# A change to a kernel

A Trainium2 kernel in raw Bass. Each change is traced through the code before it is run; then its result is given, and at the end why.

## The inputs

From the reference program:

~~~python
kernel_name = 'mk_gps_d2_gnn_r64_6ef481'
~~~

The reference program's inputs, by name, type and shape:

~~~text
x: float32 [128, 512]
src: int32 [2048]
dst: int32 [2048]
edge_weight: float32 [2048]
L0_gnn_W_gcn: float32 [2, 512, 512]
L0_gnn_b_gcn: float32 [2, 512]
L0_gnn_W_mlp: float32 [2, 512, 512]
L0_gnn_b_mlp: float32 [2, 512]
L0_mix_Wq: float32 [512, 512]
L0_mix_Wkv: float32 [1024, 512]
L0_ffn_Wg: float32 [512, 8]
L0_ffn_W1: float32 [8, 512, 1024]
L0_ffn_b1: float32 [8, 1024]
L0_ffn_W2: float32 [8, 1024, 512]
L0_ffn_b2: float32 [8, 512]
L1_gnn_W: float32 [512, 512]
L1_gnn_b: float32 [512]
L1_gnn_diffusion_weights: float32 [4]
L1_mix_W_qkv: float32 [512, 1536]
L1_mix_W_out: float32 [512, 512]
L1_mix_b_out: float32 [512]
L1_ffn_gate_w: float32 [512, 16]
L1_ffn_routing_bias: float32 [16]
L1_ffn_w1: float32 [16, 512, 1365]
L1_ffn_w2: float32 [16, 512, 1365]
L1_ffn_w3: float32 [16, 1365, 512]
L1_ffn_sw1: float32 [512, 1365]
L1_ffn_sw2: float32 [512, 1365]
L1_ffn_sw3: float32 [1365, 512]
~~~

## The kernel

This version passes the check below. Parts that the changes do not touch are left out, as marked.

~~~python
import numpy as np
import concourse.bass as bass
from concourse import mybir
ALU = mybir.AluOpType
ACT = mybir.ActivationFunctionType
AX_X = mybir.AxisListType.X
F32 = mybir.dt.float32
F32R = mybir.dt.float32r
I32 = mybir.dt.int32
P = 128
D = 512
KT = D // P
EDGES = 2048
ET = EDGES // P
EQ = 4
HEADS = 8
DH = D // HEADS
PAIRS = HEADS // 2
PW = 2 * (DH + 1)
E0 = 8
F0 = 1024
TOP0 = max(P * 2 // E0, 1)
EG = P // TOP0
GROUPS = E0 // EG
CHUNKS0 = F0 // D
E1 = 16
K1 = 4
F1 = 1365
NE = E1 + 1
CHUNK = [(0, 512), (512, 512), (1024, F1 - 1024)]
NC = len(CHUNK)
FT = -(-F1 // P)
REST = F1 - (FT - 1) * P
DOWN = [(0, 3), (3, 3), (6, 3), (9, 2)]
HT_CHUNK = [(0, 4), (4, 4), (8, 3)]
UNITS = 2 * KT + len(DOWN)
PAIRS_N = 6
SLOT = 3 * D
LN_EPS = 1e-5
ATT_EPS = 1e-6
LEAK = 0.01
TINY = 1e-37
def even(n):
    return n + n % 2
def up32(n):
    return -(-n // 32) * 32
def gps_kernel(nc, x, src, dst, edge_weight, gcn_w, gcn_b, mlp_w, mlp_b, wq, wkv, wg0, w1_0, b1_0, w2_0, b2_0,
               gnn_w, gnn_b, diffusion, wqkv, wout, bout, gate_w, gate_b, w1, w2, w3, sw1, sw2, sw3, out):
    base = up32(nc.sbuf_base)
    size_a = 2 * EG * KT * D * 4
    at_a = base
    size_up = up32(F1 * 4)
    size_pair = 2 * SLOT * 4
    at_b = at_a + size_a
    size_b = size_a
    at_c = at_b + size_b
    size_c = 4 * KT * D * 4
    at_d = at_c + size_c
    def place(name, shape, dt, at):
        return nc.alloc_sbuf_tensor_at(name, shape, dt, offset=at)
    class Cursor:
        def __init__(self, at):
            self.at = at
        def __call__(self, name, shape, dt=F32):
            t = place(name, shape, dt, self.at)
            self.at += up32(int(np.prod(shape[1:])) * 4)
            return t
# ... lines 68 to 80 left out
    c = Cursor(at_a)
    w1_raw = [c(f"w1_raw{k}", [P, F1]) for k in range(KT)]
    w2_raw = [c(f"w2_raw{k}", [P, F1]) for k in range(KT)]
    at_late = c.at
    wq_sb = c("wq_sb", [P, KT, D])
    wout_sb = c("wout_sb", [P, KT, D])
    c = Cursor(at_b)
    w3_raw = [c(f"w3_raw{u}", [P, n, D]) for u, (_, n) in enumerate(DOWN)]
    pair_at = [c.at + size_pair * i for i in range(3)] + [at_c, at_c + size_pair, at_late]
    s_hi = [place(f"s_hi{i}", [P, SLOT], F32R, at) for i, at in enumerate(pair_at)]
    s_lo = [place(f"s_lo{i}", [P, SLOT], F32R, at + SLOT * 4) for i, at in enumerate(pair_at)]
    c = Cursor(at_c)
    wT_sb = c("wT_sb", [P, KT, 3 * D])
    gcn_b_row = c("gcn_b_row", [1, 2, D])
    mlp_b_row = c("mlp_b_row", [1, 2, D])
    c = Cursor(at_c)
    wk_sb = c("wk_sb", [P, KT, D])
    wv_sb = c("wv_sb", [P, KT, D])
    gnn_w_sb = c("gnn_w_sb", [P, KT, D])
    l1_rows = Cursor(c.at)
    b1_rows = c("b1_rows", [EG, GROUPS, F0])
    gnn_b_row = l1_rows("gnn_b_row", [1, D])
# ... lines 103 to 144 left out
    weights1 = d("weights1", [P, 1 + E1])
    recip = d("recip", [P, HEADS])
    rank_t = [d(f"rank_t{i}", [P, E1, E1]) for i in range(2)]
    at_e = d.at
    h = d("h", [P, FT * P])
    act_a = d("act_a", [P, F1])
    hT_hi = d("hT_hi", [P, FT, P], F32R)
    hT_lo = d("hT_lo", [P, FT, P], F32R)
    e = Cursor(at_e)
    q_phi = e("q_phi", [P, PAIRS, P])
    k_phi = e("k_phi", [P, D])
    v_aug = e("v_aug", [P, HEADS, DH + 1])
    kv_diag = e("kv_diag", [P, PAIRS, PW])
    neg_q = e("neg_q", [P, D])
# ... lines 159 to 179 left out
    ps = nc.alloc_psum_tensor("ps", [P, 8, 512], F32)
    def bank(i):
        return ps[:, i, :]
    def tiles(i):
        return ps[:, i, :].rearrange("p (t n) -> p t n", t=KT)
    def row_of(i):
        return ps[:, i:i + NC, :].rearrange("p b n -> p (b n)")[:, 0:F1]
    def poly_bank(k):
        return bank(6 - k % 2)[:, 3 * P:4 * P]
    def sem(name):
        return nc.alloc_semaphore(name)
# ... lines 191 to 200 left out
    ld_up = [[sem(f"ld_w{w}_{k}") for k in range(KT)] for w in (1, 2)]
    ld_down = [sem(f"ld_w3_{u}") for u in range(len(DOWN))]
# ... lines 203 to 226 left out
    gnn1_ps, mixT_ps, mixT_ready, wout_ps = sem("gnn1_ps"), sem("mixT_ps"), sem("mixT_ready"), sem("wout_ps")
    x_hi_ready, x_lo_ready = sem("x_hi_ready"), sem("x_lo_ready")
    gate1_ps, negmax1_ready, exp1_ready, weights_ready = sem("gate1_ps"), sem("negmax1_ready"), sem("exp1_ready"), sem("weights_ready")
    hi_ready, lo_ready, used, pads = sem("hi_ready"), sem("lo_ready"), sem("used"), sem("pads")
    act_ready, h_ready = sem("act_ready"), sem("h_ready")
    hT_ps, hT_hi_ready, hT_lo_ready = sem("hT_ps"), sem("hT_hi_ready"), sem("hT_lo_ready")
    out_ready, out_stored = sem("out_ready"), sem("out_stored")
    N_CONSTS = 7
    RANK_STEPS = 4
    def by_tile(w):
        return w.rearrange("(t p) n -> p t n", p=P)
    def row(v):
        return v.rearrange("(a n) -> a n", a=1)
    w1_0_v = w1_0.rearrange("e (t p) f -> t p e f", p=P)
    w2_0_v = w2_0.rearrange("e (t p) h -> t p e h", p=P)
    def unit_w1(e, k):
        return k if isinstance(e, int) and e == 0 else UNITS * e - KT + k
    def unit_w2(e, k):
        if isinstance(e, int) and e in (0, NE - 1):
            return unit_w1(e, KT + k)
        return UNITS * e - KT + 2 * KT + k
    def unit_w3(e, u):
        if isinstance(e, int) and e >= NE - 2:
            return UNITS * (NE - 1) - KT + KT * (e - NE + 4) + u
        return UNITS * e + UNITS + u
    def pair_of_w1(e, k):
        return (k if isinstance(e, int) and e == 0 else k - KT) % PAIRS_N
    def pair_of_w2(e, k):
        if isinstance(e, int) and e in (0, NE - 1):
            return pair_of_w1(e, KT + k)
        return (k + KT) % PAIRS_N
    def pair_of_w3(e, u):
        if isinstance(e, int) and e >= NE - 2:
            return (KT * (e - NE + 3) + u) % PAIRS_N
        return u % PAIRS_N
    block = nc.Block()
    with block as blk:
        @blk.sync
        def _(sp):
            for t, v in ((src_i, src), (dst_i, dst), (ew, edge_weight)):
                sp.dma_start(t[:], v.rearrange("(p t) -> p t", t=ET)).then_inc(ld_edges, 16)
# ... lines 268 to 274 left out
            def load_w1(g, r, t):
                sp.dma_start(tile_w1[r][:, t], w1_0_v[t, :, bass.ds(EG * g, EG), D * r:D * r + D]).then_inc(ld_u1[r][t], 16)
            def load_w2(g, r, t):
                sp.dma_start(tile_w2[r][:, t], w2_0_v[KT * r + t, :, bass.ds(EG * g, EG), :]).then_inc(ld_u2[r][t], 16)
# ... lines 279 to 299 left out
            def load_qkv(i, dst):
                sp.dma_start(dst[:], by_tile(wqkv[:, D * i:D * i + D])).then_inc(ld_qkv[i], 16)
# ... lines 302 to 313 left out
            sp.dma_start(wout_sb[:], by_tile(wout)).then_inc(ld_wout, 16)
            def load_up(raw, landed, w, k):
                sp.dma_start(raw[k][:], w[P * k:P * k + P, :]).then_inc(landed[k], 16)
            def load_down(w, u):
                t0, n = DOWN[u]
                full = n - 1 if t0 + n == FT else n
                sp.dma_start(w3_raw[u][:, 0:full], by_tile(w[P * t0:P * (t0 + full), :])).then_inc(ld_down[u], 16)
                if full < n:
                    lo, most = P * (t0 + full), REST // 16 * 16
                    sp.dma_start(w3_raw[u][0:most, full], w[lo:lo + most, :]).then_inc(ld_down[u], 16)
                    sp.dma_start(w3_raw[u][most:REST, full], w[lo + most:lo + REST, :]).then_inc(ld_down[u], 16)
            def one(w, i):
                return w[bass.ds(i, 1)].rearrange("a r n -> (a r) n")
            def next_w1(e):
                for k in range(KT):
                    sp.wait_ge(lo_ready, unit_w1(e - 1, k) + 1)
                    load_up(w1_raw, ld_up[0], one(w1, e - 1), k)
            def next_w2(e):
                for k in range(KT):
                    sp.wait_ge(lo_ready, unit_w2(e - 1, k) + 1)
                    load_up(w2_raw, ld_up[1], one(w2, e - 1), k)
            def next_w3(e):
                for u in range(len(DOWN)):
                    sp.wait_ge(lo_ready, unit_w3(e - 1, u) + 1)
                    load_down(one(w3, e - 1), u)
            for k in range(KT):
                load_up(w1_raw, ld_up[0], sw1, k)
            for k in range(KT):
                load_up(w2_raw, ld_up[1], sw2, k)
            sp.wait_ge(w1_used[1], KT * GROUPS)
            sp.dma_start(gnn_b_row[:], row(gnn_b)).then_inc(ld_l1_rows, 16)
            sp.dma_start(bout_row[:], row(bout)).then_inc(ld_l1_rows, 16)
            sp.wait_ge(w2_used[1], KT * GROUPS)
            for u in range(len(DOWN)):
                if u == len(DOWN) - 1:
                    sp.wait_ge(pads, 1)
                load_down(sw3, u)
            next_w1(1)
            next_w2(1)
            next_w1(2)
            next_w3(1)
            next_w2(2)
            with sp.Fori(3, NE - 1) as e:
                next_w1(e)
                next_w3(e - 1)
                next_w2(e)
            next_w1(NE - 1)
            next_w2(NE - 1)
            next_w3(NE - 2)
            next_w3(NE - 1)
            sp.wait_ge(out_ready, 1)
            sp.dma_start(out, xn[:]).then_inc(out_stored, 16)
            sp.wait_ge(out_stored, 16)
        @blk.gpsimd
        def _(pool):
            pg = nc.gpsimd
            n = [0]
            def then(ins):
                n[0] += 1
                ins.then_inc(pool_seq, 1)
                pool.wait_ge(pool_seq, n[0])
            pg.iota(iota[:], [[1, P]], base=0, channel_multiplier=0, allow_small_or_imprecise_dtypes=True).then_inc(consts, 1)
            pg.memset(neg_half[:], -0.5).then_inc(consts, 1)
            then(pg.memset(ident[:], 0.0))
            pg.affine_select(out=ident[:], in_=ident[:], compare_op=ALU.not_equal, fill=1.0, base=0,
                             pattern=[[-1, P]], channel_multiplier=1).then_inc(consts, 1)
            pg.memset(ones[:], 1.0).then_inc(consts, 1)
            then(pg.memset(below[:], 1.0))
            pg.affine_select(out=below[:], in_=below[:], compare_op=ALU.is_gt, fill=0.0, base=0,
                             pattern=[[-1, P]], channel_multiplier=1).then_inc(consts, 1)
            then(pg.memset(below16[:], 1.0))
            pg.affine_select(out=below16[:], in_=below16[:], compare_op=ALU.is_gt, fill=0.0, base=0,
                             pattern=[[1, E1], [-1, E1]], channel_multiplier=0).then_inc(consts, 1)
            then(pg.memset(group_rows[:], 0.0))
            v = group_rows[:].rearrange("p (j t) -> p j t", j=EG)
            pg.affine_select(out=v, in_=v, compare_op=ALU.not_equal, fill=1.0, base=0,
                             pattern=[[-1, EG], [0, TOP0]], channel_multiplier=1).then_inc(consts, 1)
            def rsqrt_var(l):
                pool.wait_ge(var_ready, l + 1)
                pg.tensor_tensor(rstd[:], var_eps[:], neg_half[:], ALU.pow).then_inc(rstd_ready, 1)
            pool.wait_ge(consts, 2)
            rsqrt_var(0)
            pool.wait_ge(deg_ready, 1)
            pg.tensor_tensor(deg[:, 1:2], deg[:, 0:1], neg_half[:], ALU.pow).then_inc(dinv_ready, 1)
            rsqrt_var(1)
            rsqrt_var(2)
            def clear_pads(pairs):
                for i in pairs:
                    pg.memset(s_hi[i][:, F1:even(F1)].bitcast(F32), 0.0).then_inc(pads, 1)
                    pg.memset(s_lo[i][:, F1:even(F1)].bitcast(F32), 0.0).then_inc(pads, 1)
            pool.wait_ge(ffn0_ps, GROUPS)
            pg.memset(w3_raw[-1][:, DOWN[-1][1] - 1], 0.0).then_inc(pads, 1)
            clear_pads(range(3))
            pool.wait_ge(gnn1_ps, 1)
            clear_pads(range(3, 5))
            rsqrt_var(3)
            pool.wait_ge(wout_ps, 1)
            clear_pads(range(5, PAIRS_N))
        @blk.scalar
        def _(act):
            a = nc.scalar
            act.dma_start(gcn_b_row[:], gcn_b.rearrange("(a l) n -> a l n", a=1)).then_inc(ld_rows, 16)
            act.dma_start(mlp_b_row[:], mlp_b.rearrange("(a l) n -> a l n", a=1)).then_inc(ld_rows, 16)
            act.dma_start(gate0_w[:], by_tile(wg0)).then_inc(ld_small, 16)
# ... lines 418 to 420 left out
            def copy_wT(i):
                act.wait_ge(wT_ps, i + 1)
                a.copy(wT_sb[:, i % KT, D * (i // KT):D * (i // KT) + D], bank(2 + i % 2)).then_inc(wT_ready, 1)
            def exp_q(l):
                act.wait_ge(negq_ready, l + 1)
                a.activation(neg_q[:], neg_q[:], ACT.Exp).then_inc(expq_ready, 1)
            def exp_k(l):
                act.wait_ge(negk_ready, l + 1)
                a.activation(neg_k[:], neg_k[:], ACT.Exp).then_inc(expk_ready, 1)
            def copy_v(l):
                act.wait_ge(v_ps, l + 1)
                a.copy(v_aug[:, :, 0:DH], bank(4).rearrange("p (h v) -> p h v", h=HEADS)).then_inc(v_ready, 1)
            def copy_ah(i):
                act.wait_ge(ah_ps, i + 1)
                a.copy(ahT[:], tiles(1)).then_inc(ah_ready, 1)
            def copy_gcn(layer):
                act.wait_ge(gcn_ps, layer + 1)
                a.copy(gcnT[:], tiles(7)).then_inc(gcn_ready, 1)
            def leaked(layer):
                act.wait_ge(mlp_ps, layer + 1)
                if layer == 0:
                    act.wait_ge(qphi_ready, 1)
                else:
                    act.wait_ge(gnn_ready, 1)
                a.mul(leak[:], bank(0), LEAK).then_inc(leak_ready, 1)
            for i in range(KT):
                copy_wT(i)
            act.wait_ge(xnT_ps, 1)
            a.copy(xnT[:], tiles(0)).then_inc(xnT_ready, 1)
            for i in range(KT, 3 * KT):
                copy_wT(i)
# ... lines 452 to 463 left out
            with act.Fori(0, GROUPS) as g:
                act.wait_ge(gather_ps, g + 1)
                a.copy(exT[:], tiles(1)).then_inc(exT_ready, 1)
                for r in range(CHUNKS0):
                    act.wait_ge(w1_used[r], KT * g + KT)
                    a.activation(mid[:], bank(3 + r), ACT.Gelu).then_inc(mid_ready, 1)
                act.wait_ge(w2_used[1], KT * g + KT)
                a.copy(unit_out[:], bank(2)).then_inc(unit_ready, 1)
            def hi_up(g, pair, raw, landed, e):
                act.wait_ge(landed, 16 * (e + 1))
                if not (isinstance(g, int) and g < PAIRS_N):
                    act.wait_ge(used, g - PAIRS_N + 1)
                a.copy(s_hi[pair][:, 0:F1], raw[:]).then_inc(hi_ready, 1)
            def hi_w1(e, k):
                hi_up(unit_w1(e, k), pair_of_w1(e, k), w1_raw[k], ld_up[0][k], e)
            def hi_w2(e, k):
                hi_up(unit_w2(e, k), pair_of_w2(e, k), w2_raw[k], ld_up[1][k], e)
            def hi_w3(e, u):
                t0, n = DOWN[u]
                act.wait_ge(ld_down[u], (48 if t0 + n == FT else 16) * (e + 1))
                act.wait_ge(used, unit_w3(e, u) - PAIRS_N + 1)
                a.copy(s_hi[pair_of_w3(e, u)][:, 0:n * D], w3_raw[u][:].rearrange("p t n -> p (t n)")).then_inc(hi_ready, 1)
            def silu(e):
                act.wait_ge(used, unit_w1(e, KT - 1) + 1)
                if not (isinstance(e, int) and e == 0):
                    act.wait_ge(h_ready, e)
                a.activation(act_a[:], row_of(0), ACT.Silu).then_inc(act_ready, 1)
            def hT_to_hi(e, c):
                act.wait_ge(hT_ps, NC * e + c + 1)
                t0, n = HT_CHUNK[c]
                a.copy(hT_hi[:, t0:t0 + n], tiles(NC + c)[:, 0:n]).then_inc(hT_hi_ready, 1)
            copy_ah(2)
            act.wait_ge(ffn0_ps, GROUPS)
            hi_w1(0, 0)
            exp_k(1)
            hi_w1(0, 1)
            copy_v(1)
# ... lines 501 to 507 left out
            act.wait_ge(xnT_ps, 4)
            a.copy(xT_hi[:], tiles(4)).then_inc(x_hi_ready, 1)
            hi_w2(0, 2)
            hi_w2(0, 3)
            act.wait_ge(negmax1_ready, 1)
            a.activation(weights1[:, 1:1 + E1], logits1[:], ACT.Exp, bias=small[:, 0:1]).then_inc(exp1_ready, 1)
            def body(e):
                for k in range(KT):
                    hi_w1(e, k)
                    if k == 1 and isinstance(e, int) and e == 1:
                        silu(0)
                hi_w3(e - 1, 0)
                hi_w3(e - 1, 1)
                hi_w3(e - 1, 2)
                hT_to_hi(e - 1, 0)
                hi_w3(e - 1, 3)
                hT_to_hi(e - 1, 1)
                hi_w2(e, 0)
                hT_to_hi(e - 1, 2)
                hi_w2(e, 1)
                silu(e)
                hi_w2(e, 2)
                hi_w2(e, 3)
            body(1)
            with act.Fori(2, NE - 1) as e:
                body(e)
            last = NE - 1
            for k in range(KT):
                hi_w1(last, k)
            hi_w2(last, 0)
            hi_w2(last, 1)
            hi_w2(last, 2)
            hT_to_hi(last - 1, 0)
            hi_w2(last, 3)
            hT_to_hi(last - 1, 1)
            hi_w3(last - 1, 0)
            hT_to_hi(last - 1, 2)
            hi_w3(last - 1, 1)
            silu(last)
            hi_w3(last - 1, 2)
            hi_w3(last - 1, 3)
            for u in range(len(DOWN)):
                hi_w3(last, u)
            for c, u in ((0, 1), (1, 2), (2, 3)):
                act.wait_ge(used, unit_w3(last - 1, u) + 1)
                hT_to_hi(last, c)
        @blk.vector
        def _(dve):
            v = nc.vector
            n_seq = [0]
            def then(ins):
                n_seq[0] += 1
                ins.then_inc(seq, 1)
                dve.wait_ge(seq, n_seq[0])
            def variance(x_in):
                then(v.bn_stats(stats[:], x_in[:]))
                then(v.bn_aggr(mean_var[:], stats[:]))
                v.tensor_scalar(var_eps[:], mean_var[:, 1:2], LN_EPS, None, ALU.add).then_inc(var_ready, 1)
            def normalise(l, x_in):
                dve.wait_ge(rstd_ready, l + 1)
                v.tensor_scalar(xn[:], x_in[:], mean_var[:, 0:1], rstd[:], ALU.subtract, ALU.mult).then_inc(xn_ready, 1)
            def layernorm(l, x_in):
                variance(x_in)
                normalise(l, x_in)
            def copy_xnT(l, i):
                dve.wait_ge(xnT_ps, l + 1)
                v.tensor_copy(xnT[:], tiles(i)).then_inc(xnT_ready, 1)
            def negative(ready, i, neg, done):
                dve.wait_ge(*ready)
                v.tensor_scalar(neg[:], bank(i), 0.0, None, ALU.min).then_inc(done, 1)
            def phi(z, ready, i, neg, done):
                dve.wait_ge(*ready)
                v.scalar_tensor_tensor(z, bank(i), 0.0, neg[:], ALU.max, ALU.add).then_inc(done, 1)
            def negative_q(l):
                negative((q_ps, l + 1), 2, neg_q, negq_ready)
            def phi_q(l):
                phi(q_phi[:].rearrange("p a n -> p (a n)"), (expq_ready, l + 1), 2, neg_q, qphi_ready)
            def negative_k(l):
                negative((k_ps, l + 1), 3, neg_k, negk_ready)
            def phi_k(l):
                phi(k_phi[:], (expk_ready, l + 1), 3, neg_k, kphi_ready)
            def keep_diagonal(l):
                dve.wait_ge(kv_ps, l + 1)
                kv = ps[:, 5:7, 0:2 * PW].rearrange("p b (i c) -> p b i c", i=2)
                own = kv_diag[:].rearrange("p (b i) c -> p b i c", i=2)
                for half in range(2):
                    rows, cols = slice(DH * half, DH * half + DH), slice(PW // 2 * half, PW // 2 * half + PW // 2)
                    last = v.tensor_copy(own[rows, :, :, cols], kv[rows, :, :, cols])
                last.then_inc(kv_ready, 1)
            def attended(l):
                dve.wait_ge(att_ps, l + 1)
                o = ps[:, 3:5, 0:2 * PW].rearrange("p b (h c) -> p b h c", h=HEADS // 2)
                r = recip[:].rearrange("p (b h) -> p b h", b=2)
                then(v.tensor_scalar(r, o[:, :, :, DH], ATT_EPS, None, ALU.add))
                then(v.reciprocal(recip[:], recip[:]))
                v.tensor_tensor(mix[:].rearrange("p (b h c) -> p b h c", b=2, c=DH), o[:, :, :, 0:DH],
                                r.unsqueeze(3).to_broadcast([P, 2, HEADS // 2, DH]), ALU.mult).then_inc(mix_ready, 1)
            def leaky(layer):
                dve.wait_ge(leak_ready, layer + 1)
                v.tensor_tensor(gnn[:], bank(0), leak[:], ALU.max).then_inc(gnn_ready, 1)
            def lo_up(g, pair, raw):
                dve.wait_ge(hi_ready, g + 1)
                v.tensor_tensor(s_lo[pair][:, 0:F1], raw[:], s_hi[pair][:, 0:F1].bitcast(F32), ALU.subtract).then_inc(lo_ready, 1)
            def lo_w1(e, k):
                lo_up(unit_w1(e, k), pair_of_w1(e, k), w1_raw[k])
            def lo_w2(e, k):
                lo_up(unit_w2(e, k), pair_of_w2(e, k), w2_raw[k])
            def lo_w3(e, u):
                n = DOWN[u][1] * D
                dve.wait_ge(hi_ready, unit_w3(e, u) + 1)
                pair = pair_of_w3(e, u)
                v.tensor_tensor(s_lo[pair][:, 0:n], w3_raw[u][:].rearrange("p t n -> p (t n)"),
                                s_hi[pair][:, 0:n].bitcast(F32), ALU.subtract).then_inc(lo_ready, 1)
            def fill_attention():
                v.memset(kv_diag[:], 0.0)
                v.memset(v_aug[:, :, DH:DH + 1], 1.0)
            fill_attention()
# ... lines 625 to 633 left out
                def of_edge(t):
                    return t[:, EQ * q:EQ * q + EQ].bitcast(F32).unsqueeze(2).to_broadcast([P, EQ, P])
# ... lines 636 to 661 left out
            def power(k):
                dve.wait_ge(poly_ps, k)
                v.tensor_copy(poly_a[:, k], poly_bank(k)).then_inc(poly_ready, 1)
                dve.wait_ge(poly_ready, k + 1)
                then(v.scalar_tensor_tensor(polyT[:], poly_a[:, k], diff_w[:, k:k + 1], polyT[:], ALU.mult, ALU.add))
# ... lines 667 to 701 left out
            with dve.Fori(0, GROUPS) as g:
                steps = [0]
                def then_next(ins):
                    steps[0] += 1
                    ins.then_inc(rank_seq, 1)
                    dve.wait_ge(rank_seq, RANK_STEPS * g + steps[0])
# ... lines 708 to 721 left out
                for r in range(CHUNKS0):
                    dve.wait_ge(midT_ps, CHUNKS0 * g + r + 1)
                    v.tensor_copy(midT[:], tiles(5)).then_inc(midT_ready, 1)
            dve.wait_ge(ffn0_ps, GROUPS)
            then(v.tensor_copy(x2[:], bank(7)))
# ... lines 727 to 739 left out
            dve.wait_ge(mixT_ps, 1)
            v.tensor_copy(mixT[:], tiles(0)).then_inc(mixT_ready, 1)
            lo_w1(0, 2)
            lo_w1(0, 3)
# ... lines 744 to 747 left out
            dve.wait_ge(x_hi_ready, 1)
            v.tensor_tensor(xT_lo[:], tiles(4), xT_hi[:].bitcast(F32), ALU.subtract).then_inc(x_lo_ready, 1)
            copy_xnT(3, 4)
            def gated(e):
                dve.wait_ge(act_ready, e + 1)
                dve.wait_ge(used, unit_w2(e, KT - 1) + 1)
                if not (isinstance(e, int) and e == 0):
                    dve.wait_ge(hT_ps, NC * e)
                v.scalar_tensor_tensor(h[:, 0:F1], act_a[:], weights1[:, bass.ds(e, 1)], row_of(NC),
                                       ALU.mult, ALU.mult).then_inc(h_ready, 1)
            def hT_to_lo(e, c):
                dve.wait_ge(hT_hi_ready, NC * e + c + 1)
                t0, n = HT_CHUNK[c]
                v.tensor_tensor(hT_lo[:, t0:t0 + n], tiles(NC + c)[:, 0:n], hT_hi[:, t0:t0 + n].bitcast(F32),
                                ALU.subtract).then_inc(hT_lo_ready, 1)
            def router_max():
                dve.wait_ge(gate1_ps, 1)
                then(v.tensor_copy(logits1[:], bank(7)[:, 0:E1]))
                then(v.reduce_max(small[:, 2:3], logits1[:], AX_X))
                v.tensor_scalar(small[:, 0:1], small[:, 2:3], -1.0, None, ALU.mult).then_inc(negmax1_ready, 1)
# ... lines 768 to 787 left out
            def body(e):
                for k in range(KT):
                    lo_w1(e, k)
                gated(e - 1)
                lo_w3(e - 1, 0)
                lo_w3(e - 1, 1)
                hT_to_lo(e - 1, 0)
                lo_w3(e - 1, 2)
                hT_to_lo(e - 1, 1)
                lo_w3(e - 1, 3)
                hT_to_lo(e - 1, 2)
                for k in range(KT):
                    lo_w2(e, k)
            body(1)
            with dve.Fori(2, NE - 1) as e:
                body(e)
            last = NE - 1
            for k in range(KT):
                lo_w1(last, k)
            gated(last - 1)
            lo_w2(last, 0)
            lo_w2(last, 1)
            hT_to_lo(last - 1, 0)
            lo_w2(last, 2)
            hT_to_lo(last - 1, 1)
            lo_w2(last, 3)
            hT_to_lo(last - 1, 2)
            for u in range(len(DOWN)):
                lo_w3(last - 1, u)
            lo_w3(last, 0)
            gated(last)
            for u in range(1, len(DOWN)):
                lo_w3(last, u)
            for c in range(NC):
                hT_to_lo(last, c)
            dve.wait_ge(used, unit_w3(last, len(DOWN) - 1) + 1)
            v.tensor_tensor(xn[:], bank(6), x3[:], ALU.add).then_inc(out_ready, 1)
        @blk.tensor
        def _(pe):
            t_ = nc.tensor
            mm = t_.matmul
            def transpose_x(l, i):
                pe.wait_ge(xn_ready, l + 1)
                for k in range(KT):
                    last = t_.transpose(tiles(i)[:, k], xn[:, P * k:P * k + P], ident[:])
                last.then_inc(xnT_ps, 1)
            def project_q(w, ms=range(KT)):
                for m in ms:
                    for k in range(KT):
                        last = mm(tiles(2)[:, m], w[:, k, P * m:P * m + P], xnT[:, k], start=(k == 0), stop=(k == KT - 1))
                if KT - 1 in ms:
                    last.then_inc(q_ps, 1)
            def project_kv(i, done, w, ks=range(KT)):
                for k in ks:
                    last = mm(bank(i), xnT[:, k], w[:, k], start=(k == 0), stop=(k == KT - 1))
                if KT - 1 in ks:
                    last.then_inc(done, 1)
            def keys_values(l):
                pe.wait_ge(kphi_ready, l + 1)
                pe.wait_ge(v_ready, l + 1)
                for p in range(PAIRS):
                    last = mm(ps[:, 5 + p // 2, PW * (p % 2):PW * (p % 2) + PW], k_phi[:, P * p:P * p + P],
                              v_aug[:, 2 * p:2 * p + 2].rearrange("p h c -> p (h c)"), start=True, stop=True)
                last.then_inc(kv_ps, 1)
            def attend(l):
                pe.wait_ge(kv_ready, l + 1)
                pe.wait_ge(qphi_ready, l + 1)
                for p in range(PAIRS):
                    last = mm(ps[:, 3 + p // 2, PW * (p % 2):PW * (p % 2) + PW], q_phi[:, p], kv_diag[:, p], start=True, stop=True)
                last.then_inc(att_ps, 1)
            def neighbours(rows, adj):
                for k in range(KT):
                    last = mm(tiles(1)[:, k], rows[:, P * k:P * k + P], adj[:], start=True, stop=True)
                last.then_inc(ah_ps, 1)
# ... lines 862 to 874 left out
            def count_edges(q):
                pe.wait_ge(hot_ready, q + 1)
                for t in range(EQ):
                    last = mm(bank(7)[:, 0:3 * P], hot_src[q % 2][:, t], hot_dst[q % 2][:, t].rearrange("p a n -> p (a n)"),
                              start=(q == 0 and t == 0), stop=(q == ET // EQ - 1 and t == EQ - 1))
                last.then_inc(hot_used, 1)
            def power(k):
                pe.wait_ge(poly_ready, k)
                if k == 1:
                    last = t_.transpose(poly_bank(1), poly_a[:, 0], ident[:])
                elif k < 4:
                    last = mm(poly_bank(k), poly_a[:, 0], poly_a[:, k - 1], start=True, stop=True)
                else:
                    last = mm(poly_bank(4)[0:1, :], ones[:, 0:1], polyT[:], start=True, stop=True)
                last.then_inc(poly_ps, 1)
            def gcn_product(layer):
                pe.wait_ge(ld_rows, 32)
                pe.wait_ge(ld_gcn[layer], 16)
                pe.wait_ge(ah_ready, layer + 1)
                for m in range(KT):
                    mm(tiles(7)[:, m], gcn_b_row[:, layer, P * m:P * m + P], ones[0:1, :], start=True, stop=False)
                    for k in range(KT):
                        last = mm(tiles(7)[:, m], gcn_w_sb[layer][:, k, P * m:P * m + P], ahT[:, k],
                                  start=False, stop=(k == KT - 1))
                last.then_inc(gcn_ps, 1)
            def mlp_product(layer):
                pe.wait_ge(ld_mlp[layer], 16)
                mm(bank(0), ones[0:1, :], mlp_b_row[:, layer], start=True, stop=False)
                pe.wait_ge(gcn_ready, layer + 1)
                for k in range(KT):
                    last = mm(bank(0), gcnT[:, k], mlp_w_sb[layer][:, k], start=False, stop=(k == KT - 1))
                last.then_inc(mlp_ps, 1)
            def keep_warm(steps, i):
                for _ in range(steps):
                    mm(tiles(i), ident[:], ones[:].unsqueeze(1).to_broadcast([P, KT, P]), start=True, stop=True)
# ... lines 910 to 967 left out
            with pe.Fori(0, GROUPS) as g:
# ... lines 969 to 1000 left out
                pe.wait_ge(scatter_ready, g + 1)
                mm(bank(7), scatter[:], unit_out[:], start=False, stop=True, skip_group_check=True).then_inc(ffn0_ps, 1)
            transpose_x(2, 0)
            pe.wait_ge(poly_ready, 4)
# ... lines 1005 to 1032 left out
            transpose_x(3, 4)
            def up(g, pair, i, k):
                pe.wait_ge(lo_ready, g + 1)
                hi, lo = s_hi[pair], s_lo[pair]
                for c0, n in CHUNK:
                    for w in (hi, lo):
                        mm(bank(i + c0 // D)[:, 0:even(n)], xT_hi[:, k], w[:, c0:c0 + even(n)], start=(k == 0 and w is hi), stop=False)
                if isinstance(g, int) and g == 0:
                    pe.wait_ge(x_lo_ready, 1)
                for c0, n in CHUNK:
                    last = mm(bank(i + c0 // D)[:, 0:even(n)], xT_lo[:, k], hi[:, c0:c0 + even(n)], start=False, stop=(k == KT - 1))
                last.then_inc(used, 1)
            def up_w1(e, k):
                if k == 0 and not (isinstance(e, int) and e == 0):
                    pe.wait_ge(act_ready, e)
                up(unit_w1(e, k), pair_of_w1(e, k), 0, k)
            def up_w2(e, k):
                if k == 0 and not (isinstance(e, int) and e == 0):
                    pe.wait_ge(hT_lo_ready, NC * e)
                up(unit_w2(e, k), pair_of_w2(e, k), NC, k)
            def transpose_h(e, c):
                pe.wait_ge(h_ready, e + 1)
                t0, n = HT_CHUNK[c]
                for t in range(n):
                    last = t_.transpose(tiles(NC + c)[:, t], h[:, P * (t0 + t):P * (t0 + t) + P], ident[:])
                last.then_inc(hT_ps, 1)
            def down(e, u):
                pe.wait_ge(lo_ready, unit_w3(e, u) + 1)
                pair = pair_of_w3(e, u)
                t0, n = DOWN[u]
                for i in range(n):
                    t = t0 + i
                    if u == 0 and i == 0 or t % KT == 0:
                        pe.wait_ge(hT_lo_ready, NC * e + t // KT + 1)
                    rows = REST if t == FT - 1 else P
                    for a, w in ((hT_hi, s_hi), (hT_hi, s_lo), (hT_lo, s_hi)):
                        first = isinstance(e, int) and e == 0 and t == 0 and a is hT_hi and w is s_hi
                        final = isinstance(e, int) and e == NE - 1 and t == FT - 1 and a is hT_lo
                        last = mm(bank(6), a[0:rows, t], w[pair][0:rows, D * i:D * i + D], start=first, stop=final)
                last.then_inc(used, 1)
            pe.wait_ge(pads, 2 * PAIRS_N + 1)
            pe.wait_ge(x_hi_ready, 1)
            for k in range(KT):
                up_w1(0, k)
                if k == 1:
                    pe.wait_ge(xnT_ready, 4)
                    for j in range(KT):
                        mm(bank(7)[:, 0:E1], xnT[:, j], gate1_w[:, j], start=(j == 0), stop=False)
                    mm(bank(7)[:, 0:E1], ones[0:1, :], gate1_b[:], start=False, stop=True).then_inc(gate1_ps, 1)
            for k in range(KT):
                up_w2(0, k)
            def body(e):
                up_w1(e, 0)
                up_w1(e, 1)
                transpose_h(e - 1, 0)
                up_w1(e, 2)
                transpose_h(e - 1, 1)
                up_w1(e, 3)
                transpose_h(e - 1, 2)
                for u in range(len(DOWN)):
                    down(e - 1, u)
                for k in range(KT):
                    up_w2(e, k)
            body(1)
            with pe.Fori(2, NE - 1) as e:
                body(e)
            last_e = NE - 1
            up_w1(last_e, 0)
            up_w1(last_e, 1)
            transpose_h(last_e - 1, 0)
            up_w1(last_e, 2)
            transpose_h(last_e - 1, 1)
            up_w1(last_e, 3)
            transpose_h(last_e - 1, 2)
            for k in range(KT):
                up_w2(last_e, k)
            down(last_e - 1, 0)
            down(last_e - 1, 1)
            transpose_h(last_e, 0)
            down(last_e - 1, 2)
            transpose_h(last_e, 1)
            down(last_e - 1, 3)
            transpose_h(last_e, 2)
            for u in range(len(DOWN)):
                down(last_e, u)
_INS = ["x", "src", "dst", "edge_weight", "L0_gnn_W_gcn", "L0_gnn_b_gcn", "L0_gnn_W_mlp", "L0_gnn_b_mlp",
        "L0_mix_Wq", "L0_mix_Wkv", "L0_ffn_Wg", "L0_ffn_W1", "L0_ffn_b1", "L0_ffn_W2", "L0_ffn_b2", "L1_gnn_W",
        "L1_gnn_b", "L1_gnn_diffusion_weights", "L1_mix_W_qkv", "L1_mix_W_out", "L1_mix_b_out", "L1_ffn_gate_w",
        "L1_ffn_routing_bias", "L1_ffn_w1", "L1_ffn_w2", "L1_ffn_w3", "L1_ffn_sw1", "L1_ffn_sw2", "L1_ffn_sw3"]
def kernel(**inputs):
    import concourse.bacc as bacc
    from concourse.bass_utils import run_bass_kernel_spmd
    nc = bacc.Bacc("TRN2", target_bir_lowering=False, num_devices=1)
    arrays, args = {}, []
    for name in _INS:
        a = np.ascontiguousarray(inputs[name])
        arrays[f"in_{name}"] = a
        args.append(nc.dram_tensor(f"in_{name}", a.shape, mybir.dt.from_np(a.dtype), kind="ExternalInput").ap())
    args.append(nc.dram_tensor("out_x", (P, D), F32, kind="ExternalOutput").ap())
    gps_kernel(nc, *args)
    r = run_bass_kernel_spmd(nc, [arrays], core_ids=[0])
    return r.results[0]["out_x"]
~~~

## The check

Each version is built for the chip and then run in the instruction-level simulator with its race detector on. The run must end, and the outputs must be finite and agree with the reference within bounds. A version can fail by a data race, a semaphore race, a deadlock, NaN or inf, wrong values, a read of memory that it has not written, or a refusal by the build. The simulator fills memory that was never written with NaN and refuses most reads of bytes that still belong to an earlier tile. The race detector takes semaphore waits and drains, with what follows from them, as order. Queue order serves between TensorE's matmuls and transposes, except in the row-tile case below; on another engine it does not order a compute instruction's write after an earlier compute instruction's read, whatever the distance. It also counts as data races, when nothing orders them, two engines on one PSUM bank and 32-partition quadrant, reads included; two matmuls from different row tiles of one tiling mode into one bank and quadrant; and two Pool instructions in which different Q7 cores both read or both write the same 16 partitions, the cores being counted from each operand's start partition. A wait on an engine's compute instruction covers its earlier compute instructions. Most reads of SBUF or PSUM bytes last written under another tensor's name are refused, padding included.

## Change 1, to the kernel above

~~~diff
--- before.py
+++ after.py
@@ -33,7 +33,8 @@
 REST = F1 - (FT - 1) * P
 DOWN = [(0, 3), (3, 3), (6, 3), (9, 2)]
 HT_CHUNK = [(0, 4), (4, 4), (8, 3)]
-UNITS = 2 * KT + len(DOWN)
+STAGED = len(DOWN) - 1
+UNITS = 2 * KT + STAGED
 PAIRS_N = 6
 SLOT = 3 * D
 LN_EPS = 1e-5
@@ -86,7 +87,7 @@
     wout_sb = c("wout_sb", [P, KT, D])
     c = Cursor(at_b)
     w3_raw = [c(f"w3_raw{u}", [P, n, D]) for u, (_, n) in enumerate(DOWN)]
-    pair_at = [c.at + size_pair * i for i in range(3)] + [at_c, at_c + size_pair, at_late]
+    pair_at = [at_c, at_c + size_pair, at_late] + [c.at + size_pair * i for i in range(3)]
     s_hi = [place(f"s_hi{i}", [P, SLOT], F32R, at) for i, at in enumerate(pair_at)]
     s_lo = [place(f"s_lo{i}", [P, SLOT], F32R, at + SLOT * 4) for i, at in enumerate(pair_at)]
     c = Cursor(at_c)
@@ -148,8 +149,9 @@
     at_e = d.at
     h = d("h", [P, FT * P])
     act_a = d("act_a", [P, F1])
-    hT_hi = d("hT_hi", [P, FT, P], F32R)
-    hT_lo = d("hT_lo", [P, FT, P], F32R)
+    hT_hi = d("hT_hi", [P, DOWN[-1][0], P], F32R)
+    hT_lo = d("hT_lo", [P, DOWN[-1][0], P], F32R)
+    hT = d("hT", [P, DOWN[-1][1], P])
     e = Cursor(at_e)
     q_phi = e("q_phi", [P, PAIRS, P])
     k_phi = e("k_phi", [P, D])
@@ -230,6 +232,7 @@
     hi_ready, lo_ready, used, pads = sem("hi_ready"), sem("lo_ready"), sem("used"), sem("pads")
     act_ready, h_ready = sem("act_ready"), sem("h_ready")
     hT_ps, hT_hi_ready, hT_lo_ready = sem("hT_ps"), sem("hT_hi_ready"), sem("hT_lo_ready")
+    hT_ready, raw_used = sem("hT_ready"), sem("raw_used")
     out_ready, out_stored = sem("out_ready"), sem("out_stored")
     N_CONSTS = 7
     RANK_STEPS = 4
@@ -240,25 +243,30 @@
     w1_0_v = w1_0.rearrange("e (t p) f -> t p e f", p=P)
     w2_0_v = w2_0.rearrange("e (t p) h -> t p e h", p=P)
     def unit_w1(e, k):
-        return k if isinstance(e, int) and e == 0 else UNITS * e - KT + k
+        return k if isinstance(e, int) and e == 0 else UNITS * e - STAGED + k
     def unit_w2(e, k):
         if isinstance(e, int) and e in (0, NE - 1):
             return unit_w1(e, KT + k)
-        return UNITS * e - KT + 2 * KT + k
+        return UNITS * e - STAGED + KT + STAGED + k
     def unit_w3(e, u):
         if isinstance(e, int) and e >= NE - 2:
-            return UNITS * (NE - 1) - KT + KT * (e - NE + 4) + u
-        return UNITS * e + UNITS + u
-    def pair_of_w1(e, k):
-        return (k if isinstance(e, int) and e == 0 else k - KT) % PAIRS_N
-    def pair_of_w2(e, k):
+            return unit_w1(NE - 1, 2 * KT + STAGED * (e - NE + 2) + u)
+        return UNITS * e + UNITS - STAGED + KT + u
+    def place_w1(e, k):
+        return (STAGED + k) % UNITS if isinstance(e, int) and e == 0 else k
+    def place_w2(e, k):
         if isinstance(e, int) and e in (0, NE - 1):
-            return pair_of_w1(e, KT + k)
-        return (k + KT) % PAIRS_N
-    def pair_of_w3(e, u):
+            return place_w1(e, KT + k)
+        return KT + STAGED + k
+    def place_w3(e, u):
         if isinstance(e, int) and e >= NE - 2:
-            return (KT * (e - NE + 3) + u) % PAIRS_N
-        return u % PAIRS_N
+            return (2 * KT + STAGED * (e - NE + 2) + u) % UNITS
+        return KT + u
+    def pair_at_place(place):
+        return place % PAIRS_N
+    def since_last_use(place):
+        before = [n for n in range(1, UNITS + 1) if pair_at_place((place - n) % UNITS) == pair_at_place(place)]
+        return before[0]
     block = nc.Block()
     with block as blk:
         @blk.sync
@@ -328,14 +336,17 @@
                 for k in range(KT):
                     sp.wait_ge(lo_ready, unit_w1(e - 1, k) + 1)
                     load_up(w1_raw, ld_up[0], one(w1, e - 1), k)
-            def next_w2(e):
-                for k in range(KT):
+            def next_w2(e, ks=range(KT)):
+                for k in ks:
                     sp.wait_ge(lo_ready, unit_w2(e - 1, k) + 1)
                     load_up(w2_raw, ld_up[1], one(w2, e - 1), k)
             def next_w3(e):
-                for u in range(len(DOWN)):
+                for u in range(STAGED):
                     sp.wait_ge(lo_ready, unit_w3(e - 1, u) + 1)
                     load_down(one(w3, e - 1), u)
+            def next_w3_raw(e):
+                sp.wait_ge(raw_used, e)
+                load_down(one(w3, e - 1), STAGED)
             for k in range(KT):
                 load_up(w1_raw, ld_up[0], sw1, k)
             for k in range(KT):
@@ -345,22 +356,26 @@
             sp.dma_start(bout_row[:], row(bout)).then_inc(ld_l1_rows, 16)
             sp.wait_ge(w2_used[1], KT * GROUPS)
             for u in range(len(DOWN)):
-                if u == len(DOWN) - 1:
-                    sp.wait_ge(pads, 1)
                 load_down(sw3, u)
             next_w1(1)
             next_w2(1)
             next_w1(2)
             next_w3(1)
-            next_w2(2)
+            next_w2(2, range(KT // 2))
+            next_w3_raw(1)
+            next_w2(2, range(KT // 2, KT))
             with sp.Fori(3, NE - 1) as e:
                 next_w1(e)
                 next_w3(e - 1)
-                next_w2(e)
+                next_w2(e, range(KT // 2))
+                next_w3_raw(e - 1)
+                next_w2(e, range(KT // 2, KT))
             next_w1(NE - 1)
             next_w2(NE - 1)
             next_w3(NE - 2)
+            next_w3_raw(NE - 2)
             next_w3(NE - 1)
+            next_w3_raw(NE - 1)
             sp.wait_ge(out_ready, 1)
             sp.dma_start(out, xn[:]).then_inc(out_stored, 16)
             sp.wait_ge(out_stored, 16)
@@ -402,13 +417,12 @@
                     pg.memset(s_hi[i][:, F1:even(F1)].bitcast(F32), 0.0).then_inc(pads, 1)
                     pg.memset(s_lo[i][:, F1:even(F1)].bitcast(F32), 0.0).then_inc(pads, 1)
             pool.wait_ge(ffn0_ps, GROUPS)
-            pg.memset(w3_raw[-1][:, DOWN[-1][1] - 1], 0.0).then_inc(pads, 1)
-            clear_pads(range(3))
+            clear_pads((3, 4, 5))
             pool.wait_ge(gnn1_ps, 1)
-            clear_pads(range(3, 5))
+            clear_pads((0, 1))
             rsqrt_var(3)
             pool.wait_ge(wout_ps, 1)
-            clear_pads(range(5, PAIRS_N))
+            clear_pads((2,))
         @blk.scalar
         def _(act):
             a = nc.scalar
@@ -469,20 +483,23 @@
                     a.activation(mid[:], bank(3 + r), ACT.Gelu).then_inc(mid_ready, 1)
                 act.wait_ge(w2_used[1], KT * g + KT)
                 a.copy(unit_out[:], bank(2)).then_inc(unit_ready, 1)
-            def hi_up(g, pair, raw, landed, e):
+            def pair_free(g, place):
+                since = since_last_use(place)
+                if not (isinstance(g, int) and g < since):
+                    act.wait_ge(used, g - since + 1)
+            def hi_up(g, place, raw, landed, e):
                 act.wait_ge(landed, 16 * (e + 1))
-                if not (isinstance(g, int) and g < PAIRS_N):
-                    act.wait_ge(used, g - PAIRS_N + 1)
-                a.copy(s_hi[pair][:, 0:F1], raw[:]).then_inc(hi_ready, 1)
+                pair_free(g, place)
+                a.copy(s_hi[pair_at_place(place)][:, 0:F1], raw[:]).then_inc(hi_ready, 1)
             def hi_w1(e, k):
-                hi_up(unit_w1(e, k), pair_of_w1(e, k), w1_raw[k], ld_up[0][k], e)
+                hi_up(unit_w1(e, k), place_w1(e, k), w1_raw[k], ld_up[0][k], e)
             def hi_w2(e, k):
-                hi_up(unit_w2(e, k), pair_of_w2(e, k), w2_raw[k], ld_up[1][k], e)
+                hi_up(unit_w2(e, k), place_w2(e, k), w2_raw[k], ld_up[1][k], e)
             def hi_w3(e, u):
-                t0, n = DOWN[u]
-                act.wait_ge(ld_down[u], (48 if t0 + n == FT else 16) * (e + 1))
-                act.wait_ge(used, unit_w3(e, u) - PAIRS_N + 1)
-                a.copy(s_hi[pair_of_w3(e, u)][:, 0:n * D], w3_raw[u][:].rearrange("p t n -> p (t n)")).then_inc(hi_ready, 1)
+                n = DOWN[u][1]
+                act.wait_ge(ld_down[u], 16 * (e + 1))
+                pair_free(unit_w3(e, u), place_w3(e, u))
+                a.copy(s_hi[pair_at_place(place_w3(e, u))][:, 0:n * D], w3_raw[u][:].rearrange("p t n -> p (t n)")).then_inc(hi_ready, 1)
             def silu(e):
                 act.wait_ge(used, unit_w1(e, KT - 1) + 1)
                 if not (isinstance(e, int) and e == 0):
@@ -491,7 +508,10 @@
             def hT_to_hi(e, c):
                 act.wait_ge(hT_ps, NC * e + c + 1)
                 t0, n = HT_CHUNK[c]
-                a.copy(hT_hi[:, t0:t0 + n], tiles(NC + c)[:, 0:n]).then_inc(hT_hi_ready, 1)
+                split = min(n, DOWN[-1][0] - t0)
+                a.copy(hT_hi[:, t0:t0 + split], tiles(NC + c)[:, 0:split]).then_inc(hT_hi_ready, 1)
+                if split < n:
+                    a.copy(hT[:], tiles(NC + c)[:, split:n]).then_inc(hT_ready, 1)
             copy_ah(2)
             act.wait_ge(ffn0_ps, GROUPS)
             hi_w1(0, 0)
@@ -520,7 +540,6 @@
                 hi_w3(e - 1, 1)
                 hi_w3(e - 1, 2)
                 hT_to_hi(e - 1, 0)
-                hi_w3(e - 1, 3)
                 hT_to_hi(e - 1, 1)
                 hi_w2(e, 0)
                 hT_to_hi(e - 1, 2)
@@ -545,12 +564,13 @@
             hi_w3(last - 1, 1)
             silu(last)
             hi_w3(last - 1, 2)
-            hi_w3(last - 1, 3)
-            for u in range(len(DOWN)):
+            for u in range(STAGED):
                 hi_w3(last, u)
-            for c, u in ((0, 1), (1, 2), (2, 3)):
+            for c, u in ((0, 1), (1, 2)):
                 act.wait_ge(used, unit_w3(last - 1, u) + 1)
                 hT_to_hi(last, c)
+            act.wait_ge(raw_used, NE - 1)
+            hT_to_hi(last, 2)
         @blk.vector
         def _(dve):
             v = nc.vector
@@ -605,17 +625,18 @@
             def leaky(layer):
                 dve.wait_ge(leak_ready, layer + 1)
                 v.tensor_tensor(gnn[:], bank(0), leak[:], ALU.max).then_inc(gnn_ready, 1)
-            def lo_up(g, pair, raw):
+            def lo_up(g, place, raw):
                 dve.wait_ge(hi_ready, g + 1)
+                pair = pair_at_place(place)
                 v.tensor_tensor(s_lo[pair][:, 0:F1], raw[:], s_hi[pair][:, 0:F1].bitcast(F32), ALU.subtract).then_inc(lo_ready, 1)
             def lo_w1(e, k):
-                lo_up(unit_w1(e, k), pair_of_w1(e, k), w1_raw[k])
+                lo_up(unit_w1(e, k), place_w1(e, k), w1_raw[k])
             def lo_w2(e, k):
-                lo_up(unit_w2(e, k), pair_of_w2(e, k), w2_raw[k])
+                lo_up(unit_w2(e, k), place_w2(e, k), w2_raw[k])
             def lo_w3(e, u):
                 n = DOWN[u][1] * D
                 dve.wait_ge(hi_ready, unit_w3(e, u) + 1)
-                pair = pair_of_w3(e, u)
+                pair = pair_at_place(place_w3(e, u))
                 v.tensor_tensor(s_lo[pair][:, 0:n], w3_raw[u][:].rearrange("p t n -> p (t n)"),
                                 s_hi[pair][:, 0:n].bitcast(F32), ALU.subtract).then_inc(lo_ready, 1)
             def fill_attention():
@@ -758,6 +779,7 @@
             def hT_to_lo(e, c):
                 dve.wait_ge(hT_hi_ready, NC * e + c + 1)
                 t0, n = HT_CHUNK[c]
+                n = min(n, DOWN[-1][0] - t0)
                 v.tensor_tensor(hT_lo[:, t0:t0 + n], tiles(NC + c)[:, 0:n], hT_hi[:, t0:t0 + n].bitcast(F32),
                                 ALU.subtract).then_inc(hT_lo_ready, 1)
             def router_max():
@@ -794,7 +816,6 @@
                 hT_to_lo(e - 1, 0)
                 lo_w3(e - 1, 2)
                 hT_to_lo(e - 1, 1)
-                lo_w3(e - 1, 3)
                 hT_to_lo(e - 1, 2)
                 for k in range(KT):
                     lo_w2(e, k)
@@ -812,15 +833,15 @@
             hT_to_lo(last - 1, 1)
             lo_w2(last, 3)
             hT_to_lo(last - 1, 2)
-            for u in range(len(DOWN)):
+            for u in range(STAGED):
                 lo_w3(last - 1, u)
             lo_w3(last, 0)
             gated(last)
-            for u in range(1, len(DOWN)):
+            for u in range(1, STAGED):
                 lo_w3(last, u)
             for c in range(NC):
                 hT_to_lo(last, c)
-            dve.wait_ge(used, unit_w3(last, len(DOWN) - 1) + 1)
+            dve.wait_ge(raw_used, NE)
             v.tensor_tensor(xn[:], bank(6), x3[:], ALU.add).then_inc(out_ready, 1)
         @blk.tensor
         def _(pe):
@@ -1045,11 +1066,12 @@
             def up_w1(e, k):
                 if k == 0 and not (isinstance(e, int) and e == 0):
                     pe.wait_ge(act_ready, e)
-                up(unit_w1(e, k), pair_of_w1(e, k), 0, k)
+                up(unit_w1(e, k), pair_at_place(place_w1(e, k)), 0, k)
             def up_w2(e, k):
                 if k == 0 and not (isinstance(e, int) and e == 0):
                     pe.wait_ge(hT_lo_ready, NC * e)
-                up(unit_w2(e, k), pair_of_w2(e, k), NC, k)
+                    pe.wait_ge(hT_ready, e)
+                up(unit_w2(e, k), pair_at_place(place_w2(e, k)), NC, k)
             def transpose_h(e, c):
                 pe.wait_ge(h_ready, e + 1)
                 t0, n = HT_CHUNK[c]
@@ -1058,19 +1080,26 @@
                 last.then_inc(hT_ps, 1)
             def down(e, u):
                 pe.wait_ge(lo_ready, unit_w3(e, u) + 1)
-                pair = pair_of_w3(e, u)
+                pair = pair_at_place(place_w3(e, u))
                 t0, n = DOWN[u]
                 for i in range(n):
                     t = t0 + i
                     if u == 0 and i == 0 or t % KT == 0:
                         pe.wait_ge(hT_lo_ready, NC * e + t // KT + 1)
-                    rows = REST if t == FT - 1 else P
                     for a, w in ((hT_hi, s_hi), (hT_hi, s_lo), (hT_lo, s_hi)):
                         first = isinstance(e, int) and e == 0 and t == 0 and a is hT_hi and w is s_hi
-                        final = isinstance(e, int) and e == NE - 1 and t == FT - 1 and a is hT_lo
-                        last = mm(bank(6), a[0:rows, t], w[pair][0:rows, D * i:D * i + D], start=first, stop=final)
+                        last = mm(bank(6), a[:, t], w[pair][:, D * i:D * i + D], start=first, stop=False)
                 last.then_inc(used, 1)
-            pe.wait_ge(pads, 2 * PAIRS_N + 1)
+            def down_raw(e):
+                pe.wait_ge(ld_down[STAGED], 48 * (e + 1))
+                pe.wait_ge(hT_ready, e + 1)
+                t0, n = DOWN[STAGED]
+                for i in range(n):
+                    rows = REST if t0 + i == FT - 1 else P
+                    final = isinstance(e, int) and e == NE - 1 and i == n - 1
+                    last = mm(bank(6), hT[0:rows, i], w3_raw[STAGED][0:rows, i], start=False, stop=final)
+                last.then_inc(raw_used, 1)
+            pe.wait_ge(pads, 2 * PAIRS_N)
             pe.wait_ge(x_hi_ready, 1)
             for k in range(KT):
                 up_w1(0, k)
@@ -1089,8 +1118,9 @@
                 transpose_h(e - 1, 1)
                 up_w1(e, 3)
                 transpose_h(e - 1, 2)
-                for u in range(len(DOWN)):
+                for u in range(STAGED):
                     down(e - 1, u)
+                down_raw(e - 1)
                 for k in range(KT):
                     up_w2(e, k)
             body(1)
@@ -1111,10 +1141,11 @@
             transpose_h(last_e, 0)
             down(last_e - 1, 2)
             transpose_h(last_e, 1)
-            down(last_e - 1, 3)
+            down_raw(last_e - 1)
             transpose_h(last_e, 2)
-            for u in range(len(DOWN)):
+            for u in range(STAGED):
                 down(last_e, u)
+            down_raw(last_e)
 _INS = ["x", "src", "dst", "edge_weight", "L0_gnn_W_gcn", "L0_gnn_b_gcn", "L0_gnn_W_mlp", "L0_gnn_b_mlp",
         "L0_mix_Wq", "L0_mix_Wkv", "L0_ffn_Wg", "L0_ffn_W1", "L0_ffn_b1", "L0_ffn_W2", "L0_ffn_b2", "L1_gnn_W",
         "L1_gnn_b", "L1_gnn_diffusion_weights", "L1_mix_W_qkv", "L1_mix_W_out", "L1_mix_b_out", "L1_ffn_gate_w",
~~~

### Trace

1. The diff, in order.
- Constants: STAGED=3, UNITS=2*4+3=11.
- `pair_at`: pairs 0,1 go to at_c, pair 2 to at_late, pairs 3..5 to region B.
- `hT_hi`, `hT_lo` shrink to 9 tiles; new F32 `hT` [P,2,P].
- New semaphores `hT_ready`, `raw_used`.
- New unit, place and pair arithmetic; `since_last_use`.
- SP: w3 unit 3 loads through `next_w3_raw`; the `pads` wait goes.
- Pool: the memset of `w3_raw[-1]` goes; pad order changes.
- ACT: `pair_free`; `hT_to_hi` splits chunk 2 into two copies; `hi_w3(.,3)` goes; the tail waits on `raw_used`.
- DVE: `hT_to_lo` is clipped to tile 8; the final wait is `raw_used` 17.
- PE: `down` covers u=0..2; `down_raw` uses `hT` and `w3_raw[3]` in fp32 into bank 6; `up_w2` also waits `hT_ready`; `pads` wait is 12.

2. Do the unit numbers follow the queues? e=0: w1 0..3, w2 4..7. Body 1: w1 8..11, w3(0) 12..14, w2(1) 15..18. Body 15: w1 162..165, w3(14) 166..168, w2 169..172. Tail: w1 173..176, w2 177..180, w3(15) 181..183, w3(16) 184..186. PE, DVE and ACT each take the units in that order, so `used`, `hi_ready` and `lo_ready` count correctly.

3. Does place equal (unit-8) mod 11? Unit 0 gives 3, unit 7 gives 10, unit 8 gives 0, unit 177 gives 4, unit 181 gives 8, unit 184 gives 0. All match the functions. Pairs over places 0..10 are 0,1,2,3,4,5,0,1,2,3,4. `since_last_use` is 5 for places 0..4, 11 for place 5, 6 for places 6..10. Unit 6 (place 9, pair 3) waits `used` 1, and unit 0 had pair 3. Unit 8 (pair 0) waits `used` 4, and unit 3 had pair 0. Unit 13 (pair 5) waits `used` 3, and unit 2 had pair 5. Reuse of the staging pairs is closed.

4. Does the new address order put an early unit on live bytes? Units 0,1,2 take pairs 3,4,5 in region B; units 3,4 take at_c and its neighbour; unit 5 takes at_late. Those are the addresses the same units had before. Pool clears (3,4,5) after `ffn0_ps`, (0,1) after `gnn1_ps`, (2) after `wout_ps`: the same addresses behind the same waits. The increments total 6*2=12, and PE waits for `2 * PAIRS_N` = 12.

5. Does the missing memset leave an unwritten read? `down_raw` takes `w3_raw[STAGED][0:rows, i]`, rows=128 for tile 9 and 85 for tile 10. `load_down` writes tile 9 in full, then rows 0:80 and 80:85 of tile 10, three DMAs, 48 per expert. PE waits `48 * (e + 1)`. Rows 85..127 are no longer read by anyone. The first load still waits `w2_used[1]`, like its three siblings. Closed.

6. Can `w3_raw[3]` be reloaded under its reader? `next_w3_raw(e)` waits `raw_used` >= e, which `down_raw(e-1)` raises from its last matmul. Expert 1 waits 1, expert 16 waits 16. Matmuls complete in program order by the Trainium skill's TensorE page, so both tiles have been read. Closed.

7. `hT` storage: hT_hi 4608 + hT_lo 4608 + hT 1024 = 10240 bytes, against 11264 before, inside the old footprint. ACT writes all of `hT` from `tiles(5)[:, 1:3]` before `hT_ready` rises, and `down_raw` waits e+1. Overwriting: in a body, `hT_to_hi(e-1,2)` waits `hT_ps`, raised by a transpose queued after `down_raw(e-2)`. In the tail, `act.wait_ge(raw_used, NE - 1)` = 16 precedes it. Both operands of the new matmul are F32 in SBUF with K=128 or 85 starting at partition 0; the output is bank 6 with `start=False`, so the accumulated sum is kept.

8. Deadlock in the tail? `up_w2(16,0)` waits `hT_ready` 16, hence ACT's `hT_to_hi(15,2)`. Before it ACT needs, for units 177..180, `used` 173, 168, 174, 175, and for unit 181 `used` 176. `up_w1(16,3)` brings `used` to 177 without any of these. `gated(16)` needs 181, met after `up_w2(16,3)`. Unit 186 needs `used` 182, met by `down(15,0)`. `down_raw(15)` needs ld_down 768, whose load waits `raw_used` 15. All advance.

9. Deadlock in a middle trip? SP's `next_w3_raw(e-1)` waits for `down_raw(e-2)`, whose weights SP issued a trip before. `hi_w2(e,3)` needs `down(e-1,0)`, which needs `lo_w3(e-1,0)` and `hT_to_lo(e-1,0)`, both reachable. No cycle appears.

10. PSUM banks around the split copy. For c=2, `tiles(NC + c)` is bank 5. ACT issues, in order:
`a.copy(hT_hi[:, t0:t0 + split], tiles(NC + c)[:, 0:split]).then_inc(hT_hi_ready, 1)`
`a.copy(hT[:], tiles(NC + c)[:, split:n]).then_inc(hT_ready, 1)`
with split=min(3, 9-8)=1. Both read bank 5 across all 128 partitions. What does DVE do meanwhile? `hT_to_lo(e, 2)` waits only `hT_hi_ready` >= 3e+3, which the first copy raises, and then reads `tiles(5)[:, 0:1]`.

11. Does anything order the second ACT copy against that DVE read? DVE never waits on `hT_ready`. ACT does not wait on `hT_lo_ready` between the copies. The waits in front of the DVE read, such as `hi_ready` 15 through `lo_w3(0,2)`, are raised by earlier ACT instructions. For e=0: the first copy brings `hT_hi_ready` to 3, DVE is released, and ACT's second copy is the next one on its queue. Before the change, one ACT copy read the whole chunk and its completion released DVE, so the two engines took turns on the bank. Now they do not.

12. Do disjoint columns excuse it? The Trainium skill's PSUM page says two different engines among these on one bank and quadrant collide even at disjoint columns, ScalarE read with VectorE read included. The check counts reads as well. Same bank, same four quadrants, no order: a conflict for every expert, first at e=0.

13. The same question for chunks 0 and 1: split=4=n, a single copy, so the handover is intact. PE's next write of bank 5 waits both `hT_lo_ready` and `hT_ready`, which covers both readers. The final DVE read of bank 6 waits `raw_used` 17, set by the last accumulation.

14. Weighing: unit arithmetic, staging reuse, loads, pads and liveness close. The open fault is the bank 5 pair, ACT's `hT` copy against DVE's `hT_to_lo(e, 2)`, unordered on every schedule and met in body(1). The forecast is a data race of the PSUM bank kind.

Verdict before the run: it fails with a data race (chance of passing: 4 in 100).

### Result

The version failed with a data race.

~~~text
PsumBankConflict: PSUM bank conflict (core 0): DVE READ(ps) and the earlier Activation READ(ps) both use PSUM bank 5, partitions 0-31, and nothing orders them: the earlier instruction is Activation instruction #64 and engine DVE is only synchronized with Activation instructions through #63.
Prior Instruction I-640 : ACT TensorCopy out=[dt.float32@hT_145_set:[[256, 128], [1, 256]]] in=[dt.float32@ps_set+2688:[[4096, 128], [1, 256]]]  update:S[hT_ready]++1
Current Instruction I-1105 : DVE TensorTensor wait:S[hT_hi_ready]>=3 out=[dt.float32r@hT_lo_144_set+1024:[[1152, 128], [1, 128]]] in=[dt.float32@ps_set+2560:[[4096, 128], [1, 128]], dt.float32@hT_hi_143_set+1024:[[1152, 128], [1, 128]]] op=AluOpType.subtract  update:S[hT_lo_ready]++1
~~~

## Trying a fix

Steps 10 to 12 found this fault: I-640 is the `hT` copy, Activation #64, reading bank 5. I-1105 is `hT_to_lo(0, 2)`, whose `hT_hi_ready` >= 3 covers only #63. Issuing the `hT` copy first puts both reads behind that wait.

~~~diff
--- before.py
+++ after.py
@@ -510,7 +510,7 @@
                 t0, n = HT_CHUNK[c]
                 split = min(n, DOWN[-1][0] - t0)
-                a.copy(hT_hi[:, t0:t0 + split], tiles(NC + c)[:, 0:split]).then_inc(hT_hi_ready, 1)
                 if split < n:
                     a.copy(hT[:], tiles(NC + c)[:, split:n]).then_inc(hT_ready, 1)
+                a.copy(hT_hi[:, t0:t0 + split], tiles(NC + c)[:, 0:split]).then_inc(hT_hi_ready, 1)
             copy_ah(2)
             act.wait_ge(ffn0_ps, GROUPS)
~~~

The copy that raises `hT_hi_ready` is now ACT's last read of bank 5, so DVE's wait covers both reads for every expert. Counts, waits and storage are unchanged, and `up_w2` still waits for `hT_lo_ready` and `hT_ready`, so PE cannot overwrite the bank early. No new cycle arises. The remaining risk is a later fault that this stop hid, in the tail, the loads or left-out lines that share memory; the printed orders there appear closed. Chance of passing: 89 in 100.

The patched version passed the check.

The run confirms the reorder for every expert in the simulator; the patched version was not run on a chip. It cures the fault: both ACT reads of bank 5 complete before DVE is released. It gives up DVE's start beside the `hT` copy, which the bank rule forbids anyway. A DVE wait for `hT_ready` >= e + 1 in `hT_to_lo`, chunk 2 only, was another place to mend.

## Why change 1 failed

The deciding rule is in the check and on the Trainium skill's PSUM page: one engine at a time on a bank and quadrant, reads and disjoint columns included. Before the change, a single ACT copy read the whole chunk and its own increment released DVE. That page measured a collision error and mostly wrong data when a ScalarE read and a VectorE read overlap, so a chip is exposed; not run there.

The trace in hindsight. The forecast was right. Steps 10 to 12 decided it, and they hold: the split, the single semaphore that releases DVE, and the shared bank 5. The failure came at the first expert, as step 12 placed it. The result settles the doubt asked in step 11, whether any DVE wait covers the second ACT copy: none did. The trace named no second fault, and the patched version passes with the unit, pair and pad arithmetic of steps 2 to 5 unchanged.

To carry over. When one PSUM evacuation is split into two instructions, check that each access of another engine to that bank and quadrant is ordered before or after each of the two. An access that is to follow both has to wait for the last of them, even where it reads only the columns or results of the first.
